# A change to a kernel

A Trainium2 kernel in raw Bass. Each change is traced through the code before it is run; then its result is given, and at the end why.

## The inputs

From the reference program:

~~~python
kernel_name = 'mk_conv_preact_d2_conv_nchw32_r4_3a4aba'
~~~

The reference program's inputs, by name, type and shape:

~~~text
x: float32 [8, 32, 128, 128]
L0_conv_weight: float32 [32, 32, 3, 3]
L0_conv_bias: float32 [32]
L1_conv_weight1: float32 [32, 32, 36]
L1_conv_weight2: float32 [32, 32, 36]
~~~

## The kernel

This version passes the check below. Parts that the changes do not touch are left out, as marked.

~~~python
from contextlib import ExitStack
import numpy as np
import concourse.bass as bass
from concourse import mybir
F32 = mybir.dt.float32
F16 = mybir.dt.float16
I32 = mybir.dt.int32
ALU = mybir.AluOpType
ACT = mybir.ActivationFunctionType
AX = mybir.AxisListType
ABSMAX = bass.bass_isa.ReduceOp.absmax
B, C, IMG = 8, 32, 128
P = 128
QUADS = 4
BLK = IMG // 2
COLS = BLK * BLK
PAD = BLK + 2
BANK = 512
ROWS = BANK // BLK
UNITS = 4
UBANKS = 2
UCOLS = UBANKS * BANK
UROWS = UBANKS * ROWS
SLOTS = 3
A_ROWS = [0, 2 * ROWS + 1, 4 * ROWS + 1, 6 * ROWS + 1, BLK]
H_ROWS = [0, ROWS + 1, 2 * ROWS + 1, 4 * ROWS + 1, 6 * ROWS + 1, BLK]
C1_BANKS = [0, 2, 4, 6, 7, 8]
C1_PARTS = len(C1_BANKS) - 1
H_PIECES = len(H_ROWS) - 1
ACT_STATS = 1
TAPS = 9
KEEP_H, KEEP_LAST_H, KEEP_Q, KEEP_A = 8, 24, 18, 22
KSIZE = 36
GN_MEMBERS = 2 * QUADS
IN_MEMBERS = QUADS
MAXV = 127.0
ROUND = 12582912.0
GN_EPS = 1e-5
IN_EPS = 1e-5
SLOPE = 0.2
WMAX_STEP = 17
ACT_SCALE = 256.0
W_SCALE = 1024.0
def disco_psi():
    h, w, cutoff, nr, nphi = 64, 64, 0.02, 6, 7
    r_max = int(np.floor(cutoff * (min(h, w) - 1)))
    iy, ix = np.meshgrid(np.arange(-r_max, r_max + 1), np.arange(-r_max, r_max + 1), indexing="ij")
    y, x = iy * (1.0 / (h - 1)), ix * (1.0 / (w - 1))
# ... lines 49 to 53 left out
    for j in range(1, nr):
        rad = np.maximum(0.0, 1.0 - np.abs(r - j * dr) / dr) * inside
        for k in range(nphi):
            d = np.abs(np.mod(phi - k * dphi + np.pi, 2.0 * np.pi) - np.pi)
            basis.append(rad * np.maximum(0.0, 1.0 - d / dphi))
    return np.stack(basis).astype(np.float32)
def shape_constants():
    p = np.arange(P)
    quad, ch = p // C, p % C
    same_group = (ch[:, None] // 2 == ch[None, :] // 2)
    same_channel = (ch[:, None] == ch[None, :])
    gn_mask = (np.arange(GN_MEMBERS)[None, :] == (quad + QUADS * (ch % 2))[:, None])
    in_mask = (np.arange(IN_MEMBERS)[None, :] == quad[:, None])
    plain, scaled = [1.0, 1.0, 1.0], [1.0, 1.0 / ACT_SCALE, 1.0 / ACT_SCALE ** 2]
    masks = np.concatenate([np.kron(gn_mask, plain), np.kron(gn_mask, scaled),
                            np.kron(in_mask, scaled), np.kron(in_mask, plain)], axis=1)
    return np.concatenate([same_group, same_channel, masks], axis=1).astype(np.float32)
def conv_block_kernel(nc, x_d, w0_d, bias_d, w12_d, const_d, out_d):
    psi = disco_psi()
    with ExitStack() as ctx:
        def sb(name, shape, dt):
            return ctx.enter_context(nc.sbuf_tensor(name, shape, dt))
        def sem(name):
            return ctx.enter_context(nc.semaphore(name))
        xs = sb("xs", [P, B * COLS], F32)
        hi = [sb(f"hi{p}", [P, PAD, PAD], F16) for p in range(2)]
        lo = [sb(f"lo{p}", [P, PAD, PAD], F16) for p in range(2)]
        wide = [sb(f"wide{p}", [P, COLS], F32) for p in range(2)]
        scaled = sb("scaled", [P, UCOLS], F32)
        kernels = scaled[0:C, :].bitcast(F16)
        k0 = kernels[:, 0:TAPS * C].rearrange("p (k o) -> p k o", o=C)
        k12 = kernels[:, TAPS * C:5 * TAPS * C].rearrange("p (v k o) -> p v k o", v=4, o=C)
        own0 = sb("own0", [P, 2, 2, C], F16)
        side0 = sb("side0", [P, 2, 2, C], F16)
        vert0 = sb("vert0", [P, 2, 2, C], F16)
        corn0 = sb("corn0", [P, 2, 2, C], F16)
        own12 = sb("own12", [P, 4, 2, 2, C], F16)
        side12 = sb("side12", [P, 4, 2, 2, C], F16)
        vert12 = sb("vert12", [P, 4, 2, 2, C], F16)
        const = sb("const", [P, 2 * P + 6 * (GN_MEMBERS + IN_MEMBERS)], F32)
        bias = sb("bias", [P, 1], F32)
# ... lines 95 to 112 left out
        STAGES = ("x", "x1", "c1", "c2")
        bn = {s: sb(f"bn_{s}", [P, UNITS * UBANKS, 6], F32) for s in STAGES[:-1]}
        bn["c2"] = sb("bn_c2_mixed", [P, 3 * ACT_STATS + 6 * UBANKS * (UNITS - ACT_STATS)], F32)
        c2_sum = sb("c2_sum", [P, ACT_STATS], F32)
        c2_square = sb("c2_square", [P, ACT_STATS], F32)
# ... lines 118 to 127 left out
        def staged(cols):
            nonlocal stage_at
            v = xs[:, stage_at:stage_at + cols]
            stage_at += cols
            return v
        w12 = staged(2 * KSIZE * C)[0:C].rearrange("p (v k o) -> p v k o", v=2, k=KSIZE)
        kern = staged(2 * TAPS * C)[0:C].rearrange("p (v k o) -> p v k o", v=2, k=TAPS)
        kern_s = staged(2 * TAPS * C)[0:C].rearrange("p (v k o) -> p v k o", v=2, k=TAPS)
        w0 = staged(TAPS * C)[0:C]
        w0_s = staged(TAPS * C)[0:C]
        ring = ctx.enter_context(nc.psum_tensor("ring", [P, SLOTS, UBANKS, BANK], F32))
        gathered_gn = ctx.enter_context(nc.psum_tensor("gathered_gn", [P, BANK], F32))
        gathered_in = ctx.enter_context(nc.psum_tensor("gathered_in", [P, BANK], F32))
        gather_ps = {s: (gathered_gn if s in ("x", "x1") else gathered_in)[:, at:at + 3 * members[s]]
                     for s, at in (("x", 0), ("x1", 0), ("c1", 0), ("c2", BANK // 2))}
        gather_w = {s: const[:, 0:P] if s in ("x", "x1") else const[:, P:2 * P] for s in STAGES}
        mask, at = {}, 2 * P
        for s in STAGES:
            mask[s] = const[:, at:at + 3 * members[s]].rearrange("p (j e) -> p j e", e=3)
            at += 3 * members[s]
        small_in = sem("small_in")
        x_in = [sem(f"x_in{par}") for par in range(2)]
        w_step = sem("w_step")
        wmax_done = sem("wmax_done")
        kernels_ready = sem("kernels_ready")
        weights_ready = sem("weights_ready")
        x_summed = sem("x_summed")
        neg_mean_done = sem("neg_mean_done")
        own_x_step = sem("own_x_step")
        gn_wide = [sem(f"gn_wide{par}") for par in range(2)]
        gn_max = sem("gn_max")
        amax_step = sem("amax_step")
        sx_done = sem("sx_done")
        q_step = sem("q_step")
        quant_known = sem("quant_known")
        stat_bn = {s: sem(f"stat_bn_{s}") for s in STAGES}
        stat_step = {s: sem(f"stat_step_{s}") for s in STAGES}
        spread_ready = {s: sem(f"spread_ready_{s}") for s in STAGES}
        gathered = {s: sem(f"gathered_{s}") for s in STAGES}
        moments_ready = {s: sem(f"moments_ready_{s}") for s in STAGES}
        pool_step = {s: sem(f"pool_step_{s}") for s in STAGES}
        centre_ready = sem("centre_ready")
        norm_ready = {s: sem(f"norm_ready_{s}") for s in STAGES}
        q_scaled = sem("q_scaled")
        q_ready = sem("q_ready")
        a_ready = sem("a_ready")
        h_norm = sem("h_norm")
        h_act = sem("h_act")
        h_ready = sem("h_ready")
        a_low = sem("a_low")
        h_low = sem("h_low")
        conv_done = [sem(f"conv{v}_done") for v in range(3)]
        x1_done = sem("x1_done")
        taken = [x1_done] + [sem(f"conv{v}_taken") for v in (1, 2)]
        c2_summed = sem("c2_summed")
        h2_norm = sem("h2_norm")
        h2_act = sem("h2_act")
        out_ready = sem("out_ready")
        stored = sem("stored")
        def hold(eng, semaphore, value):
            eng.wait_ge(semaphore, value)
            eng.nop(nofuse=True)
        def xs_cols(b, u, n=UCOLS):
            return xs[:, bass.ds(b * COLS + u * UCOLS, n)]
        def grid(ap):
            return ap.rearrange("p (r c) -> p r c", c=BLK)
        def inner(tile, u):
            return tile[:, 1 + u * UROWS:1 + (u + 1) * UROWS, 1:1 + BLK]
        def wide_u(par, u):
            return wide[par][:, u * UCOLS:(u + 1) * UCOLS]
        def rows_of(tile, r0, r1):
            return tile[:, 1 + r0:1 + r1, 1:1 + BLK]
        def wide_rows(par, r0, r1):
            return wide[par][:, r0 * BLK:r1 * BLK]
        def slot_ap(n):
            return ring[:, n % SLOTS, :, :].rearrange("p b c -> p (b c)")
        POOL_GN = [*range(2, B, 2), B - 3]
        def x_moments(par):
            return moments_x2 if par else moments["x"]
        FIRST = {1: 0, 0: 4, 2: 8}
        block = ctx.enter_context(nc.Block())
        @block.sync
        def _(sp):
            def load(b, par):
                sp.dma_start(xs_cols(b, 0, COLS), x_d[bass.ds(b, 1), :, :].rearrange("b p n -> (b p) n")
                             ).then_inc(x_in[par], 16)
            sp.dma_start(w12.rearrange("p v k o -> p (v k o)"), w12_d[:, :]).then_inc(small_in, 16)
            sp.dma_start(w0, w0_d[:, :]).then_inc(small_in, 16)
            sp.dma_start(bias[:], bias_d[:, :]).then_inc(small_in, 16)
            sp.dma_start(const[:], const_d[:, :]).then_inc(small_in, 16)
            load(0, 0)
            load(1, 1)
            with sp.Fori(0, B // 2 - 2) as i:
                for par in range(2):
                    sp.wait_ge(x_in[par], 16 * (i + 1))
                    load(2 * i + 2 + par, par)
            sp.wait_ge(kernels_ready, 1)
            for par in range(2):
                sp.wait_ge(x_in[par], 16 * (B // 2 - 1))
                load(B - 2 + par, par)
            with sp.Fori(0, B - 1) as b:
                for half in range(2):
                    sp.wait_ge(out_ready, UNITS * (b + 2) + 2 * half + 2)
                    sp.dma_start(out_d[bass.ds(b, 1), :, 2 * half * UCOLS:2 * (half + 1) * UCOLS]
                                 .rearrange("b p n -> (b p) n"),
                                 xs_cols(b, 2 * half, 2 * UCOLS)).then_inc(stored, 16)
            for u in range(UNITS):
                sp.wait_ge(out_ready, UNITS * (B + 1) + u + 1)
                sp.dma_start(out_d[B - 1, :, u * UCOLS:(u + 1) * UCOLS],
                             xs_cols(B - 1, u)).then_inc(stored, 16)
            sp.wait_ge(stored, 16 * (2 * (B - 1) + UNITS))
        @block.scalar
        def _(act):
            def assemble(kernel, own, side, vert, corn):
                k = kernel.rearrange("p (ty tx) o -> p tx ty o", ty=3)
                last = None
                for qx in range(2):
                    for qy in range(2):
                        q = slice(C * (2 * qx + qy), C * (2 * qx + qy + 1))
                        nc.scalar.copy(own[q, :, :, :], k[:, 1 - qx:3 - qx, 1 - qy:3 - qy, :])
                        dx = -1 if qx else 1
                        nc.scalar.copy(side[q, 1 - qx, :, :], k[:, 1 - dx, 1 - qy:3 - qy, :])
                        dy = -1 if qy else 1
                        last = nc.scalar.copy(vert[q, :, 1 - qy, :], k[:, 1 - qx:3 - qx, 1 - dy, :])
                        if corn is not None:
                            last = nc.scalar.copy(corn[q, 1 - qx, 1 - qy, :], k[:, 1 - dx, 1 - dy, :])
                return last
            def assemble12(v):
                return assemble(k12[:, v, :, :], own12[:, v], side12[:, v], vert12[:, v], None)
            act.wait_ge(kernels_ready, 1)
            assemble(k0, own0, side0, vert0, corn0)
            for v in range(2):
                assemble12(v)
            def gn_x(b, par):
                hold(act, norm_ready["x"], b + 1)
                hold(act, gn_max, b + 1)
                nc.scalar.activation(wide[par][:], xs_cols(b, 0, COLS), ACT.Identity,
                                     bias=gn_shift[:, bass.ds(b, 1)],
                                     scale=gn_scale[:, bass.ds(b, 1)]).then_inc(gn_wide[par], 1)
            def x_sums(b, n, par=0):
                junk = [tile[1][:, 1:1 + BLK, 1:1 + BLK] for tile in (hi, lo)]
                hold(act, x_in[par], 16 * (n + 1) if par == 0 else 16 * (B // 2))
                nc.scalar.activation(junk[0], grid(xs_cols(b, 0, COLS)), ACT.Identity, scale=-1.0 / COLS,
                                     accum_out=x_neg_mean[:, bass.ds(b, 1)]).then_inc(neg_mean_done, 1)
                hold(act, neg_mean_done, n)
                nc.scalar.activation(junk[1], grid(xs_cols(b, 0, COLS)), ACT.Square, bias=x_neg_mean[:, bass.ds(b, 1)],
                                     accum_out=x_square[:, bass.ds(b, 1)]).then_inc(x_summed, 1)
# ... lines 275 to 283 left out
            def quant_affine(b, par, u):
                if u or not isinstance(b, int) or b:
                    hold(act, q_ready, UNITS * b + u)
                nc.scalar.activation(scaled[:], xs_cols(b, u), ACT.Identity,
                                     bias=q_shift[:, bass.ds(b, 1)],
                                     scale=q_scale[:, bass.ds(b, 1)]).then_inc(q_scaled, 1)
            def take1(t, par, n):
                k0, k1 = C1_BANKS[n:n + 2]
                act.wait_ge(conv_done[1], C1_PARTS * t + n + 1)
                bank = k0 % UBANKS
                nc.scalar.copy(wide_rows(par, k0 * ROWS, k1 * ROWS),
                               ring[:, (FIRST[1] + k0 // UBANKS) % SLOTS, bank:bank + k1 - k0, :]
                               .rearrange("p b c -> p (b c)")).then_inc(taken[1], 1)
            def take2(t, par, u):
                act.wait_ge(conv_done[2], UNITS * t + u + 1)
                slot = slot_ap(FIRST[2] + u)
                if u >= ACT_STATS:
                    nc.scalar.copy(wide_u(par, u), slot).then_inc(taken[2], 1)
                    return
                nc.scalar.activation(wide_u(par, u), slot, ACT.Identity, accum_out=c2_sum[:, u:u + 1]
                                     ).then_inc(c2_summed, 1)
                hold(act, c2_summed, ACT_STATS * t + u + 1)
                nc.scalar.activation(slot, slot, ACT.Square, bias=c2_sum[:, u:u + 1], scale=-float(UCOLS),
                                     accum_out=c2_square[:, u:u + 1]).then_inc(taken[2], 1)
            def split_x1(b, par, n):
                r0, r1 = A_ROWS[n:n + 2]
                if n == 0:
                    hold(act, norm_ready["x1"], b + 1)
                hold(act, out_ready, UNITS * b + (r1 - 1) // UROWS + 1)
                x1 = xs[:, bass.ds(b * COLS + r0 * BLK, (r1 - r0) * BLK)]
                nc.scalar.activation(wide_rows(par, r0, r1), x1, ACT.Identity,
                                     bias=shift["x1"][:], scale=scale["x1"][:])
                nc.scalar.activation(rows_of(hi[par], r0, r1), grid(x1), ACT.Identity,
                                     bias=shift["x1"][:], scale=scale["x1"][:]).then_inc(a_ready, 1)
            def norm_h(t, par, n):
                if n == 0:
                    hold(act, norm_ready["c1"], t + 1)
                rows = wide_rows(par, *H_ROWS[n:n + 2])
                nc.scalar.activation(rows, rows, ACT.Identity,
                                     bias=shift["c1"][:], scale=scale["c1"][:]).then_inc(h_norm, 1)
            def high_h(t, par, n):
                r0, r1 = H_ROWS[n:n + 2]
                act.wait_ge(h_act, H_PIECES * t + n + 1)
                nc.scalar.copy(rows_of(hi[par], r0, r1), grid(wide_rows(par, r0, r1))).then_inc(h_ready, 1)
            def norm_h2(t, par, u):
                if u == 0:
                    hold(act, norm_ready["c2"], t + 1)
                nc.scalar.activation(wide_u(par, u), wide_u(par, u), ACT.Identity,
                                     bias=shift["c2"][:], scale=scale["c2"][:]).then_inc(h2_norm, 1)
            def period(t, par, before=True, now=True, after=True):
                other = 1 - par
                if before:
                    norm_h(t - 1, other, 4)
                    high_h(t - 1, other, 3)
                if after:
                    quant_affine(t + 1, other, 0)
                if before:
                    take2(t - 1, other, 0)
                    high_h(t - 1, other, 4)
                    take2(t - 1, other, 1)
                if now:
                    split_x1(t, par, 0)
                if before:
                    take2(t - 1, other, 2)
                if now:
                    split_x1(t, par, 1)
                if before:
                    take2(t - 1, other, 3)
                if now:
                    split_x1(t, par, 2)
                    split_x1(t, par, 3)
                if after:
                    quant_affine(t + 1, other, 1)
                if now:
                    take1(t, par, 0)
                if before:
                    norm_h2(t - 1, other, 0)
                if after:
                    quant_affine(t + 1, other, 2)
                if now:
                    take1(t, par, 1)
                if before:
                    norm_h2(t - 1, other, 1)
                if after:
                    quant_affine(t + 1, other, 3)
                if before:
                    norm_h2(t - 1, other, 2)
                if now:
                    for u in range(2, 5):
                        take1(t, par, u)
                    norm_h(t, par, 0)
                    norm_h(t, par, 1)
                    high_h(t, par, 0)
                    norm_h(t, par, 2)
                    high_h(t, par, 1)
                if before:
                    norm_h2(t - 1, other, 3)
                if now:
                    high_h(t, par, 2)
                    norm_h(t, par, 3)
            act.wait_ge(quant_known, 1)
            act.wait_ge(weights_ready, 1)
            period(-1, 1, before=False, now=False)
            period(0, 0, before=False)
            with act.Fori(0, B // 2 - 1) as i:
                period(2 * i + 1, 1)
                period(2 * i + 2, 0)
            period(B - 1, 1, after=False)
            period(B, 0, now=False, after=False)
        @block.gpsimd
        def _(pool):
            pool.wait_ge(w_step, WMAX_STEP)
            nc.gpsimd.partition_all_reduce(wmax_all[:], wmax[:], P, ABSMAX).then_inc(wmax_done, 1)
            def normalise(s, b, source, eps, mean_unit, scale_ap, shift_ap, offset=None):
                hold(pool, moments_ready[s], b + 1)
                nc.gpsimd.tensor_scalar(var_eps[s][:], source[:, 1:2], 1.0, eps, ALU.mult, ALU.add
# ... lines 400 to 423 left out
            def norm_x1(b):
                normalise("x1", b, moments["x1"], GN_EPS / ACT_SCALE ** 2, ACT_SCALE, scale["x1"][:], shift["x1"][:],
                          offset=bias[:])
            def norm_c(v, t):
                normalise(f"c{v}", t, moments[f"c{v}"], in_eps[:, v - 1:v], ACT_SCALE if v == 1 else 1.0,
                          scale[f"c{v}"][:], shift[f"c{v}"][:])
            def period(t, par, before=True, now=True, after=True):
                if before:
                    norm_c(1, t - 1)
                if now:
                    norm_x1(t)
                if before:
                    norm_c(2, t - 1)
# ... lines 437 to 444 left out
        def _(dve):
            steps = [0]
            def w_link(ins):
                steps[0] += 1
                ins.then_inc(w_step, 1)
                dve.wait_ge(w_step, steps[0])
            for p in range(2):
# ... lines 452 to 500 left out
            def bn_unit(s, b, u, src):
                for h in range(UBANKS):
                    ins = nc.vector.bn_stats(bn[s][:, u * UBANKS + h, :], src(h))
                if u == UNITS - 1:
                    ins.then_inc(stat_bn[s], 1)
            def spread_stats(s, b):
                hold(dve, stat_bn[s], b + 1)
                ins = nc.vector.bn_aggr(own_stat[s][:, 1:3], bn[s][:])
                ins.then_inc(stat_step[s], 1)
                if s == "x1":
                    dve.wait_ge(stat_step[s], 2 * b + 1)
# ... lines 512 to 519 left out
            def group_moments(s, b):
                hold(dve, gathered[s], b + 1)
                nc.vector.bn_aggr(moments[s][:], gather_ps[s]).then_inc(moments_ready[s], 1)
            def x_stats(b, par, i):
                hold(dve, x_in[par], 16 * (i + 1))
                for u in range(UNITS):
                    bn_unit("x", b, u, lambda h: xs[:, bass.ds(b * COLS + u * UCOLS + h * BANK, BANK)])
            def x_spread(b, bn_count):
                hold(dve, stat_bn["x"], bn_count)
                x_members(b, nc.vector.bn_aggr(own_stat["x"][:, 1:3], bn["x"][:]))
            def x_spread_sums(b, n):
                hold(dve, x_summed, n)
                nc.vector.tensor_scalar(own_stat["x"][:, 1:2], x_neg_mean[:, bass.ds(b, 1)], -1.0, None, ALU.mult)
                x_members(b, nc.vector.tensor_scalar(own_stat["x"][:, 2:3], x_square[:, bass.ds(b, 1)], 1.0 / COLS,
                                                     None, ALU.mult))
            def x_members(b, last):
                last.then_inc(own_x_step, 1)
                dve.wait_ge(own_x_step, b + 1)
                nc.vector.tensor_tensor(spread["x"][:], mask["x"],
                                        own_stat["x"][:].unsqueeze(1).to_broadcast([P, GN_MEMBERS, 3]),
                                        ALU.mult).then_inc(spread_ready["x"], 1)
            def x_group(b, par, first=False):
                hold(dve, gathered["x"], b + 1)
                if not first:
                    hold(dve, norm_ready["x"], b - 1)
                nc.vector.bn_aggr(x_moments(par)[:], gather_ps["x"]).then_inc(moments_ready["x"], 1)
            def x_max(b, par, n):
                dve.wait_ge(gn_wide[par], n)
                nc.vector.tensor_reduce(amax[:, bass.ds(b, 1)], wide[par][:], AX.X, ALU.max,
                                        apply_absolute_value=True).then_inc(gn_max, 1)
            nc.vector.memset(amax[:], 0.0).then_inc(gn_max, 1)
            dve.wait_ge(gn_max, 1)
            nc.vector.memset(amax1[:], 0.0).then_inc(gn_max, 1)
            for b in range(2):
                x_stats(b, b, 0)
                x_spread(b, b + 1)
                x_group(b, b, first=True)
            with dve.Fori(0, B // 2 - 2) as i:
                x_stats(2 * i + 3, 1, i + 1)
# ... lines 559 to 577 left out
            dve.wait_ge(q_step, 1)
            nc.vector.tensor_scalar(dequant[:], dequant[:], 1.0 / (MAXV * MAXV), None, ALU.mult)
            nc.vector.tensor_scalar(qmul[:], sx_inv[:], MAXV, None, ALU.mult).then_inc(q_step, 1)
            dve.wait_ge(q_step, 2)
            nc.vector.tensor_scalar(q_scale[:], gn_scale[:], qmul[:], None, ALU.mult).then_inc(out_ready, 2 * UNITS)
            nc.vector.tensor_scalar(q_shift[:], gn_shift[:], qmul[:], None, ALU.mult).then_inc(quant_known, 1)
            def quantise(b, par, u):
                if u == 0 and (not isinstance(b, int) or b >= 2):
                    dve.wait_ge(conv_done[2], UNITS * (b - 1))
                dve.wait_ge(q_scaled, UNITS * b + u + 1)
                nc.vector.tensor_scalar(inner(hi[par], u), grid(scaled[:]), ROUND, -ROUND,
                                        ALU.add, ALU.add).then_inc(q_ready, 1)
            def x1_unit(b, u):
                dve.wait_ge(conv_done[0], UNITS * b + u + 1)
                nc.vector.scalar_tensor_tensor(xs_cols(b, u), slot_ap(FIRST[0] + u), dequant[:], xs_cols(b, u),
                                               ALU.mult, ALU.add).then_inc(x1_done, 1)
            def x1_stats(b, u):
                hold(dve, x1_done, UNITS * b + u + 1)
                bn_unit("x1", b, u, lambda h: xs[:, bass.ds(b * COLS + u * UCOLS + h * BANK, BANK)])
            def low_part(ready, low, rows, b, par, n):
                r0, r1 = rows[n:n + 2]
                dve.wait_ge(ready, (len(rows) - 1) * b + n + 1)
                nc.vector.tensor_tensor(rows_of(lo[par], r0, r1), grid(wide_rows(par, r0, r1)),
                                        rows_of(hi[par], r0, r1), ALU.subtract).then_inc(low, 1)
            def conv1_stats(t, par, n):
                hold(dve, taken[1], C1_PARTS * t + n + 1)
                for k in range(*C1_BANKS[n:n + 2]):
                    ins = nc.vector.bn_stats(bn["c1"][:, k, :], wide_rows(par, k * ROWS, (k + 1) * ROWS))
                if n == C1_PARTS - 1:
                    ins.then_inc(stat_bn["c1"], 1)
            def conv2_stats(t, par, u):
                hold(dve, taken[2], UNITS * t + u + 1)
                if u < ACT_STATS:
                    nc.vector.tensor_scalar(bn["c2"][:, 3 * u + 1:3 * u + 2], c2_sum[:, u:u + 1], 1.0 / UCOLS, None,
                                            ALU.mult)
                    nc.vector.tensor_scalar(bn["c2"][:, 3 * u + 2:3 * u + 3], c2_square[:, u:u + 1],
                                            1.0 / UCOLS ** 2, None, ALU.mult)
                    return
                for k in range(u * UBANKS, (u + 1) * UBANKS):
                    at = 3 * ACT_STATS + 6 * (k - ACT_STATS * UBANKS)
                    ins = nc.vector.bn_stats(bn["c2"][:, at:at + 6], wide_rows(par, k * ROWS, (k + 1) * ROWS))
                if u == UNITS - 1:
                    ins.then_inc(stat_bn["c2"], 1)
            def leaky(src, done):
                nc.vector.scalar_tensor_tensor(src, src, SLOPE, src, ALU.mult, ALU.max).then_inc(done, 1)
            def leaky_h(t, par, n):
                dve.wait_ge(h_norm, H_PIECES * t + n + 1)
                leaky(wide_rows(par, *H_ROWS[n:n + 2]), h_act)
            def leaky_out(t, par, u):
                dve.wait_ge(h2_norm, UNITS * t + u + 1)
                leaky(wide_u(par, u), h2_act)
            def output(t, par, u):
                dve.wait_ge(h2_act, UNITS * t + u + 1)
                nc.vector.scalar_tensor_tensor(xs_cols(t, u), wide_u(par, u), bias[:], xs_cols(t, u),
                                               ALU.add, ALU.add).then_inc(out_ready, 1)
            def period(t, par, before=True, now=True, after=True):
                other = 1 - par
                if after:
# ... lines 636 to 638 left out
                if now:
                    low_part(a_ready, a_low, A_ROWS, t, par, 2)
                if before:
                    group_moments("c2", t - 1)
                if now:
                    low_part(a_ready, a_low, A_ROWS, t, par, 3)
                if after:
                    quantise(t + 1, other, 1)
# ... lines 647 to 677 left out
                if now:
                    low_part(h_ready, h_low, H_ROWS, t, par, 0)
                    leaky_h(t, par, 2)
                    low_part(h_ready, h_low, H_ROWS, t, par, 1)
                if after:
                    x1_stats(t + 1, 1)
                if now:
                    low_part(h_ready, h_low, H_ROWS, t, par, 2)
                    leaky_h(t, par, 3)
                if after:
                    x1_unit(t + 1, 3)
                    x1_stats(t + 1, 2)
                if now:
                    low_part(h_ready, h_low, H_ROWS, t, par, 3)
                if after:
                    x1_stats(t + 1, 3)
                if now:
                    conv2_stats(t, par, 0)
                if after:
                    spread_stats("x1", t + 1)
                if now:
                    leaky_h(t, par, 4)
                if after:
                    group_moments("x1", t + 1)
                if before:
                    leaky_out(t - 1, other, 2)
                if now:
                    low_part(h_ready, h_low, H_ROWS, t, par, 4)
                if before:
                    leaky_out(t - 1, other, 3)
                    output(t - 1, other, 2)
                if after:
                    low_part(a_ready, a_low, A_ROWS, t + 1, other, 0)
                if now:
                    conv2_stats(t, par, 1)
                if before:
                    output(t - 1, other, 3)
                if now:
                    conv2_stats(t, par, 2)
                if after:
                    low_part(a_ready, a_low, A_ROWS, t + 1, other, 1)
                if now:
                    conv2_stats(t, par, 3)
            period(-1, 1, before=False, now=False)
            period(0, 0, before=False)
            with dve.Fori(0, B // 2 - 1) as i:
                period(2 * i + 1, 1)
                period(2 * i + 2, 0)
            period(B - 1, 1, after=False)
            period(B, 0, now=False, after=False)
        @block.tensor
        def _(pe):
            def gather(s, b):
                pe.wait_ge(spread_ready[s], b + 1)
                nc.tensor.matmul(gather_ps[s], gather_w[s], spread[s][:].rearrange("p j e -> p (j e)"),
                                 start=True, stop=True).then_inc(gathered[s], 1)
            def keep_clock(v, b, n):
                wait_slot(v, b, 0)
                for _ in range(n):
                    nc.tensor.matmul(ring[:, FIRST[v] % SLOTS, 0, :], own12[:, 0].rearrange("p x y o -> p (x y o)"),
                                     own12[:].rearrange("p v x y o -> p (v x y o)"), start=True, stop=True)
            def conv_bank(dst, k, parts, corners):
                r = k * ROWS
                def window(tile, dy, dx):
                    return tile[:, 1 + dy + r:1 + dy + r + ROWS, 1 + dx:1 + dx + BLK]
                def out(a, n):
                    return dst[a:a + n, :].rearrange("p (r c) -> p r c", c=BLK)
                own_parts = [(tile, own) for tile, own, _, _ in parts]
                for n, (tile, own) in enumerate(own_parts if corners is not None else own_parts[:-1]):
                    nc.tensor.matmul(out(0, P), own.rearrange("p x y o -> p (x y o)"), window(tile, 0, 0),
                                     start=(n == 0), stop=False)
                for tile, _, side, _ in parts:
                    for px in range(2):
                        nc.tensor.matmul(out(64 * px, 64), side[:, px].rearrange("p y o -> p (y o)"),
                                         window(tile, 0, 1 if px else -1), start=False, stop=False)
                last_tile = parts[-1][0]
                for tile, _, _, vert in parts:
                    for px in range(2):
                        for py in range(2):
                            nc.tensor.matmul(out(C * (2 * px + py), C), vert[:, px, py, :],
                                             window(tile, 1 if py else -1, 0), start=False, stop=False)
                if corners is not None:
                    for px in range(2):
                        for py in range(2):
                            ins = nc.tensor.matmul(out(C * (2 * px + py), C), corners[:, px, py, :],
                                                   window(last_tile, 1 if py else -1, 1 if px else -1),
                                                   start=False, stop=True)
                else:
                    tile, own = own_parts[-1]
                    ins = nc.tensor.matmul(out(0, P), own.rearrange("p x y o -> p (x y o)"), window(tile, 0, 0),
                                           start=False, stop=True)
                return ins
            def wait_slot(v, b, u):
                t = b - 1 if v == 0 else b
                n = FIRST[v] + u - SLOTS
                if n < 0:
                    if not isinstance(t, int) or t >= 1:
                        pe.wait_ge(taken[2], UNITS * (t - 1) + UNITS + n + 1)
                elif n < FIRST[0]:
                    if not isinstance(t, int) or t >= 0:
                        pe.wait_ge(taken[1], C1_PARTS * t + C1_BANKS.index((n + 1) * UBANKS))
                elif n < FIRST[2]:
                    if isinstance(t, int) and t == B - 1:
                        pe.wait_ge(taken[1], C1_PARTS * (t + 1))
                    else:
                        pe.wait_ge(taken[0], UNITS * (t + 1) + n - FIRST[0] + 1)
                else:
                    pe.wait_ge(taken[2], UNITS * t + n - FIRST[2] + 1)
            def conv_half(v, b, par, u, h):
                if h == 0:
                    wait_slot(v, b, u)
                dst = ring[:, (FIRST[v] + u) % SLOTS, h, :]
                k = u * UBANKS + h
                if v == 0:
                    pe.wait_ge(q_ready, UNITS * b + min(u + 1 + h, UNITS))
                    ins = conv_bank(dst, k, [(hi[par], own0[:], side0[:], vert0[:])], corn0[:])
                else:
                    low, rows = (a_low, A_ROWS) if v == 1 else (h_low, H_ROWS)
                    below = min((k + 1) * ROWS, BLK - 1)
                    pe.wait_ge(low, (len(rows) - 1) * b + next(n for n in range(1, len(rows)) if rows[n] > below))
                    c = v - 1
                    ins = conv_bank(dst, k, [(hi[par], own12[:, c], side12[:, c], vert12[:, c]),
                                             (hi[par], own12[:, 2 + c], side12[:, 2 + c], vert12[:, 2 + c]),
                                             (lo[par], own12[:, c], side12[:, c], vert12[:, c])], None)
                if (k + 1 in C1_BANKS) if v == 1 else h == UBANKS - 1:
                    ins.then_inc(conv_done[v], 1)
            def period(t, par, before=True, now=True, after=True):
                other = 1 - par
                if now:
                    for k in range(0, 3):
                        conv_half(1, t, par, *divmod(k, UBANKS))
                if before:
                    gather("c2", t - 1)
                if now:
                    for k in range(3, 8):
                        conv_half(1, t, par, *divmod(k, UBANKS))
                if after:
                    for k in range(0, 3):
                        conv_half(0, t + 1, other, *divmod(k, UBANKS))
                if now:
                    gather("c1", t)
                if after:
                    for k in range(3, 8):
                        conv_half(0, t + 1, other, *divmod(k, UBANKS))
                if now:
                    keep_clock(2, t, KEEP_H if after else KEEP_LAST_H)
                    for k in range(0, 5):
                        conv_half(2, t, par, *divmod(k, UBANKS))
                if after:
                    gather("x1", t + 1)
                if now:
                    for k in range(5, 8):
                        conv_half(2, t, par, *divmod(k, UBANKS))
            with pe.Fori(0, B) as b:
                gather("x", b)
            pe.wait_ge(weights_ready, 1)
            pe.wait_ge(amax_step, 1)
            keep_clock(0, 0, KEEP_Q)
            period(-1, 1, before=False, now=False)
            pe.wait_ge(taken[0], UNITS)
            keep_clock(1, 0, KEEP_A)
            period(0, 0, before=False)
            with pe.Fori(0, B // 2 - 1) as i:
                period(2 * i + 1, 1)
                period(2 * i + 2, 0)
            period(B - 1, 1, after=False)
            period(B, 0, now=False, after=False)
def to_blocks(a):
    b = a.shape[0]
    return a.reshape(b, C, BLK, 2, BLK, 2).transpose(0, 5, 3, 1, 2, 4).reshape(b, P, COLS)
def from_blocks(a):
    b = a.shape[0]
    return a.reshape(b, 2, 2, C, BLK, BLK).transpose(0, 3, 4, 2, 5, 1).reshape(b, C, IMG, IMG)
def kernel(x, L0_conv_weight, L0_conv_bias, L1_conv_weight1, L1_conv_weight2):
    import concourse.bacc as bacc
    from concourse.bass_utils import run_bass_kernel_spmd
    def four(a):
        return np.ascontiguousarray(np.tile(a.reshape(C, -1), (QUADS, 1)))
    w0 = np.asarray(L0_conv_weight).transpose(1, 2, 3, 0)[:, ::-1, ::-1, :]
    w12 = np.stack([np.asarray(L1_conv_weight1), np.asarray(L1_conv_weight2)]).transpose(2, 0, 3, 1)
    arrays = {
        "x_dram": np.ascontiguousarray(to_blocks(np.asarray(x))),
        "w0_dram": np.ascontiguousarray(w0.reshape(C, -1)),
        "bias_dram": four(np.asarray(L0_conv_bias)),
        "w12_dram": np.ascontiguousarray(w12.reshape(C, -1)),
        "const_dram": shape_constants(),
    }
    nc = bacc.Bacc("TRN2", target_bir_lowering=False, num_devices=1)
    ins = [nc.dram_tensor(n, a.shape, mybir.dt.from_np(a.dtype), kind="ExternalInput").ap()
           for n, a in arrays.items()]
    out = nc.dram_tensor("out_dram", (B, P, COLS), F32, kind="ExternalOutput").ap()
    conv_block_kernel(nc, *ins, out)
    r = run_bass_kernel_spmd(nc, [arrays], core_ids=[0])
    return from_blocks(r.results[0]["out_dram"])
~~~

## The check

Each version is built for the chip and then run in the instruction-level simulator with its race detector on. The run must end, and the outputs must be finite and agree with the reference within bounds. A version can fail by a data race, a semaphore race, a deadlock, NaN or inf, wrong values, a read of memory that it has not written, or a refusal by the build. The simulator fills memory that was never written with NaN and refuses most reads of bytes that still belong to an earlier tile. The race detector takes semaphore waits and drains, with what follows from them, as order. Queue order serves between TensorE's matmuls and transposes, except in the row-tile case below; on another engine it does not order a compute instruction's write after an earlier compute instruction's read, whatever the distance. It also counts as data races, when nothing orders them, two engines on one PSUM bank and 32-partition quadrant, reads included; two matmuls from different row tiles of one tiling mode into one bank and quadrant; and two Pool instructions in which different Q7 cores both read or both write the same 16 partitions, the cores being counted from each operand's start partition. A wait on an engine's compute instruction covers its earlier compute instructions. Most reads of SBUF or PSUM bytes last written under another tensor's name are refused, padding included.

## Change 1, to the kernel above

~~~diff
--- before.py
+++ after.py
@@ -736,36 +736,48 @@
                 for _ in range(n):
                     nc.tensor.matmul(ring[:, FIRST[v] % SLOTS, 0, :], own12[:, 0].rearrange("p x y o -> p (x y o)"),
                                      own12[:].rearrange("p v x y o -> p (v x y o)"), start=True, stop=True)
-            def conv_bank(dst, k, parts, corners):
+            def window(tile, k, dy, dx, q0=0, n=P):
                 r = k * ROWS
-                def window(tile, dy, dx):
-                    return tile[:, 1 + dy + r:1 + dy + r + ROWS, 1 + dx:1 + dx + BLK]
-                def out(a, n):
-                    return dst[a:a + n, :].rearrange("p (r c) -> p r c", c=BLK)
-                own_parts = [(tile, own) for tile, own, _, _ in parts]
-                for n, (tile, own) in enumerate(own_parts if corners is not None else own_parts[:-1]):
-                    nc.tensor.matmul(out(0, P), own.rearrange("p x y o -> p (x y o)"), window(tile, 0, 0),
-                                     start=(n == 0), stop=False)
-                for tile, _, side, _ in parts:
-                    for px in range(2):
-                        nc.tensor.matmul(out(64 * px, 64), side[:, px].rearrange("p y o -> p (y o)"),
-                                         window(tile, 0, 1 if px else -1), start=False, stop=False)
-                last_tile = parts[-1][0]
-                for tile, _, _, vert in parts:
+                return tile[q0:q0 + n, 1 + dy + r:1 + dy + r + ROWS, 1 + dx:1 + dx + BLK]
+            def bank_out(u, v, h, a, n):
+                return ring[a:a + n, (FIRST[v] + u) % SLOTS, h, :].rearrange("p (r c) -> p r c", c=BLK)
+            def own_banks(v, u, parts, start, stop):
+                for h in range(UBANKS):
+                    for n, (tile, own) in enumerate(parts):
+                        ins = nc.tensor.matmul(bank_out(u, v, h, 0, P), own.rearrange("p x y o -> p (x y o)"),
+                                               window(tile, u * UBANKS + h, 0, 0), start=start and n == 0,
+                                               stop=stop and n == len(parts) - 1)
+                return ins
+            def cross_rows(v, u, c, par, hs, start, stop):
+                hv = 1 - hs
+                terms = [(hi[par], c), (hi[par], 2 + c), (lo[par], c)]
+                for n, (tile, w) in enumerate(terms):
+                    first, last = start and n == 0, stop and n == len(terms) - 1
                     for px in range(2):
                         for py in range(2):
-                            nc.tensor.matmul(out(C * (2 * px + py), C), vert[:, px, py, :],
-                                             window(tile, 1 if py else -1, 0), start=False, stop=False)
-                if corners is not None:
+                            q0 = 64 * (1 - px)
+                            nc.tensor.matmul(bank_out(u, v, hs, C * (2 * px + py), C),
+                                             side12[q0:q0 + 64, w, px, py, :],
+                                             window(tile, u * UBANKS + hs, 0, 1 if px else -1, q0, 64),
+                                             start=first, stop=last)
                     for px in range(2):
                         for py in range(2):
-                            ins = nc.tensor.matmul(out(C * (2 * px + py), C), corners[:, px, py, :],
-                                                   window(last_tile, 1 if py else -1, 1 if px else -1),
-                                                   start=False, stop=True)
-                else:
-                    tile, own = own_parts[-1]
-                    ins = nc.tensor.matmul(out(0, P), own.rearrange("p x y o -> p (x y o)"), window(tile, 0, 0),
-                                           start=False, stop=True)
+                            q0 = 64 * px
+                            ins = nc.tensor.matmul(bank_out(u, v, hv, C * (2 * px + py), C),
+                                                   vert12[q0:q0 + 64, w, px, py, :],
+                                                   window(tile, u * UBANKS + hv, 1 if py else -1, 0, q0, 64),
+                                                   start=first, stop=last)
+                return ins
+            def cross_columns(u, par):
+                for h in range(UBANKS):
+                    k = u * UBANKS + h
+                    for part in range(3):
+                        for px in range(2):
+                            for py in range(2):
+                                dx, dy = (1 if px else -1), (1 if py else -1)
+                                w, dy, dx = ((side0, 0, dx), (vert0, dy, 0), (corn0, dy, dx))[part]
+                                ins = nc.tensor.matmul(bank_out(u, 0, h, C * (2 * px + py), C), w[:, px, py, :],
+                                                       window(hi[par], k, dy, dx), start=False, stop=part == 2)
                 return ins
             def wait_slot(v, b, u):
                 t = b - 1 if v == 0 else b
@@ -783,51 +795,47 @@
                         pe.wait_ge(taken[0], UNITS * (t + 1) + n - FIRST[0] + 1)
                 else:
                     pe.wait_ge(taken[2], UNITS * t + n - FIRST[2] + 1)
-            def conv_half(v, b, par, u, h):
-                if h == 0:
-                    wait_slot(v, b, u)
-                dst = ring[:, (FIRST[v] + u) % SLOTS, h, :]
-                k = u * UBANKS + h
+            def conv_unit(v, b, par, u):
+                wait_slot(v, b, u)
                 if v == 0:
-                    pe.wait_ge(q_ready, UNITS * b + min(u + 1 + h, UNITS))
-                    ins = conv_bank(dst, k, [(hi[par], own0[:], side0[:], vert0[:])], corn0[:])
-                else:
-                    low, rows = (a_low, A_ROWS) if v == 1 else (h_low, H_ROWS)
-                    below = min((k + 1) * ROWS, BLK - 1)
-                    pe.wait_ge(low, (len(rows) - 1) * b + next(n for n in range(1, len(rows)) if rows[n] > below))
-                    c = v - 1
-                    ins = conv_bank(dst, k, [(hi[par], own12[:, c], side12[:, c], vert12[:, c]),
-                                             (hi[par], own12[:, 2 + c], side12[:, 2 + c], vert12[:, 2 + c]),
-                                             (lo[par], own12[:, c], side12[:, c], vert12[:, c])], None)
-                if (k + 1 in C1_BANKS) if v == 1 else h == UBANKS - 1:
-                    ins.then_inc(conv_done[v], 1)
+                    pe.wait_ge(q_ready, UNITS * b + min(u + 2, UNITS))
+                    own_banks(0, u, [(hi[par], own0[:])], True, False)
+                    cross_columns(u, par).then_inc(conv_done[0], 1)
+                    return
+                low, rows = (a_low, A_ROWS) if v == 1 else (h_low, H_ROWS)
+                below = min((u + 1) * UROWS, BLK - 1)
+                pe.wait_ge(low, (len(rows) - 1) * b + next(n for n in range(1, len(rows)) if rows[n] > below))
+                c = v - 1
+                cross_rows(v, u, c, par, 0, True, False)
+                own_banks(v, u, [(hi[par], own12[:, c]), (hi[par], own12[:, 2 + c]), (lo[par], own12[:, c])],
+                          False, False)
+                parts_done = sum(u * UBANKS < k <= (u + 1) * UBANKS for k in C1_BANKS) if v == 1 else 1
+                cross_rows(v, u, c, par, 1, False, True).then_inc(conv_done[v], parts_done)
             def period(t, par, before=True, now=True, after=True):
                 other = 1 - par
                 if now:
-                    for k in range(0, 3):
-                        conv_half(1, t, par, *divmod(k, UBANKS))
+                    conv_unit(1, t, par, 0)
                 if before:
                     gather("c2", t - 1)
                 if now:
-                    for k in range(3, 8):
-                        conv_half(1, t, par, *divmod(k, UBANKS))
-                if after:
-                    for k in range(0, 3):
-                        conv_half(0, t + 1, other, *divmod(k, UBANKS))
+                    for u in range(1, UNITS):
+                        conv_unit(1, t, par, u)
+                if after:
+                    conv_unit(0, t + 1, other, 0)
                 if now:
                     gather("c1", t)
                 if after:
-                    for k in range(3, 8):
-                        conv_half(0, t + 1, other, *divmod(k, UBANKS))
+                    for u in range(1, UNITS):
+                        conv_unit(0, t + 1, other, u)
                 if now:
                     keep_clock(2, t, KEEP_H if after else KEEP_LAST_H)
-                    for k in range(0, 5):
-                        conv_half(2, t, par, *divmod(k, UBANKS))
+                    for u in range(0, 2):
+                        conv_unit(2, t, par, u)
                 if after:
                     gather("x1", t + 1)
                 if now:
-                    for k in range(5, 8):
-                        conv_half(2, t, par, *divmod(k, UBANKS))
+                    for u in range(2, UNITS):
+                        conv_unit(2, t, par, u)
             with pe.Fori(0, B) as b:
                 gather("x", b)
             pe.wait_ge(weights_ready, 1)
~~~

### Trace

1. The diff, hunk by hunk.
- `conv_bank` is replaced by `window`, `bank_out`, `own_banks`, `cross_rows` and `cross_columns`. They touch `ring`, `hi`, `lo`, `own0/side0/vert0/corn0`, `own12/side12/vert12`, and the start and stop flags.
- `conv_half` becomes `conv_unit`: one wait set per two-bank unit, and `conv_done[1]` raised by `parts_done`.
- The tensor-queue `period` places the gathers at unit boundaries instead of after k=2, 2 and 4.

2. Weight halves for conv 1 and 2. The old code contracted over 128 partitions with `side[:, px]` and `vert[:, px, py, :]`; the new one takes 64. Are terms lost? `side[q, 1 - qx, :, :]` fills px only from quads with qx = 1-px, that is partitions `64*(1-px)` to +63, and `q0 = 64 * (1 - px)` matches. `vert[q, :, 1 - qy, :] = k[:, 1 - qx:3 - qx, 1 - dy, :]` fills both px. For px=0, py=0 it fills quads 1 and 3 (partitions 32-63 and 96-127), while the new slice takes 0-63. Quad 3 seems to be dropped.

3. What does quad 3 hold there? qx=1 gives tx = 0 for px=0, and qy=1 gives dy=-1, hence ty=2. That is tap (2,0), a corner. `disco_psi` has `r_max = floor(0.02*63) = 1`, and a diagonal radius of 1.414/63 = 0.0224, above the cutoff 0.02; `* inside` multiplies the radial part. The lines computing `inside` are left out. The printed passing code calls `assemble(..., None)` for conv 1 and 2 and omits all corner blocks, which is correct only when corner taps are zero. For qx=px, tx=1 and the term stays. So the dropped vert rows carry only corner taps, and their residual versions at index 2+c are zero as well.

4. Coverage per bank. Call hs=0: side into bank 0, vert into bank 1. `own_banks` covers both. Call hs=1: side into bank 1, vert into bank 0. Each call runs the terms (hi,c), (hi,2+c), (lo,c), the same three as before. Every bank gets side, own and vert once per term. For conv 0, `cross_columns` gives side, vert and corner per quadrant at full K=128; splitting side from M=64 to two M=32 keeps the same columns. The tuple assigned to `w, dy, dx` is built before the names change.

5. Accumulation flags. In the first call, n=0 has start=True. The four (px,py) go to quadrants 0,1,2,3 of bank 0 for side and of bank 1 for vert. Does one start clear another's sum? PSUM Partial Sum Buffer in the Trainium skill says the clear covers the bank times the quadrants written. Each M=32 output is exactly one quadrant, so the eight starts touch eight distinct regions. All later writes use start=False on set bits and columns (512 each). `own_banks(0,...)` starts each bank at n==0 with M=128. Stops fall on the last term of the second call, once per bank and quadrant.

6. Row tiles. Rows 0-63 and 64-127 are different row tiles of one mode. In call hs=0, bank 0: px=0 has q0=64 into quadrants 0,1; px=1 has q0=0 into quadrants 2,3. Bank 1 (vert): px=0 q0=0 into 0,1; px=1 q0=64 into 2,3. Within the call, all three terms keep that pairing, so no bank-quadrant sees two row tiles.
In call hs=1, bank 0 gets vert: q0=0 into quadrants 0,1, which earlier got q0=64. Is that a collision? Between them stand six full-array matmuls of `own_banks`, three into each bank with K=128 and M=128. They belong to another tiling mode, write the same bank and quadrants, and use every row. Queue order holds from the q0=64 side matmul to the full one and from that to the q0=0 vert matmul. The conflict rule names row tiles of one mode; the pair is ordered through the full matmul. This rests on the detector following that chain, the least certain point so far.

7. Slot reuse across units. Unit 0 ends in its slot's banks; unit 1 starts in the next slot, so hs=1 of one and hs=0 of the next never share a bank. In the loop's periods the same slot returns three units later, after `wait_slot` on the reader, whose own wait on `conv_done` covers the earlier matmuls. `keep_clock` writes bank 0 of the unit's slot at full size, after the same wait.

8. Operand legality. Stationary `side12[q0:q0+64, w, px, py, :]` is [64,32], moving is [64,8,64] = 512 columns from the same start partition 0 or 64, output starts at 0/32/64/96. The Trainium skill's TensorE page allows row groups and column groups as 32-strip masks and ties the positions to operand starts. Every byte read is a subset of what the old full-partition matmuls read from the same tensors, so no new byte is first read here.

9. Waits for conv 1. UROWS=16, below = 16, 32, 48, 63; `A_ROWS` = 0,17,33,49,64 gives 1,2,3,4. Window rows reach 16(u+1), covered. For conv 2, `H_ROWS` = 0,9,17,33,49,64 gives 2,3,4,5; covered. For conv 0, `min(u + 2, UNITS)` gives 2,3,4,4: unit 0 needs row 16, from quantise unit 1, covered.

10. `conv_done[1]` counts. Edges 2,4,6,7,8: unit 0 counts {2}=1, unit 1 {4}=1, unit 2 {6}=1, unit 3 {7,8}=2; total 5 = C1_PARTS. `take1` n=3 waits 5t+4 and passes at 5t+5, after both banks of unit 3. Only one queue raises it, and the increment sits on the last matmul. An increment above 1 already occurs with `then_inc(out_ready, 2 * UNITS)`.

11. Does the coarser grain close a cycle? Conv 1 unit 3: n=0, waits `taken[1]` 5t+1, from `take1(t,0)`, which needs unit 0 and `quant_affine(t+1,1)`, which needs quantise(t+1,0); that waits conv 2 of period t-1. No loop. Conv 0 unit 0 waits taken 5t+2 and q_ready 4(t+1)+2, while quantise 1 stands in the vector queue ahead of the conv 1 statistics. Its first bank formerly needed one q piece, but `x1_unit` was released only at h=1, which already needed two.

12. Gathers. `gather("c2", t-1)` and `gather("c1", t)` now stand behind fewer matmuls than before (2 banks instead of 3), so no dependence is added ahead of them. `gather("x1", t+1)` stands behind conv 2 units 0,1, needing h_low 5t+3 and `taken[0]` 4(t+1)+3. The vector queue issues `low_part(...,2)` before `group_moments("x1", t+1)`, so it does not wait on itself. Unit 2 after the gather needs h_low 5t+4 from `low_part(...,3)`, also earlier. Unit 3 needs 5t+5, issued after group_moments, which by then has its gather. On the scalar queue `take2(t,1)` follows `high_h(t,4)`, whose `leaky_h(t,4)` precedes group_moments. Part of the vector `period` is left out, but its order is unchanged and each gather comes no later than before.

13. Overwrites of `hi` and `lo`. `high_h` writes after `norm_ready["c1"]`, hence after every conv 1 part was taken, covering all reads. `quantise` waits `conv_done[2]` 4(b-1), reached only by the last instruction of conv 2 of sample b-2. `split_x1` follows normalisation over all of conv 0. Since `conv_done` moved onto the last matmul of each unit, all the new reads are covered.

14. Weighing. Arithmetic, flags, counts and waits close. The riskiest new access is the q0=0 vert matmul into a bank and quadrant where a q0=64 side matmul wrote; the `own_banks(v, u, ...)` call between the two `cross_rows` calls closes it. Should that chain not count as order, a data race would be the first failure. The forecast is a pass.

Verdict before the run: it passes the check (chance of passing: 82 in 100).

### Result

The version failed with a data race.

~~~text
PsumBankConflict: PSUM bank conflict (core 0): PE WRITE(ring) and the earlier PE WRITE(ring) both use PSUM bank 1, partitions 0-31, and nothing orders them: the earlier instruction is PE instruction #174 and engine PE is only synchronized with PE instructions through #131. PSUM collision: two Tensor Engine matmuls from different row tiles (stationary operands at SBUF partitions 0 and 64, tiling mode 64x32) write the same PSUM bank quadrant (partitions 0-31 and 0-31) without ordering. The PE array runs different row tiles of one tiling mode concurrently; on trn2 this is NRT error 1004 (PSUM_COLLISION) at 4 or more fp32 columns per matmul and silently wrong sums at 1-2 columns.
Prior Instruction I-2291 :  PE Matmult out=[dt.float32@ring_set+512:[[3072, 32], [1, 512]]] in=[dt.float16@lo0_set+529:[[4356, 64], [66, 8], [1, 64]], dt.float16@vert12_set:[[512, 64], [1, 32]]] start_tensor_calc=False stop_tensor_calc=False tile_size=(64, 32) tile_position=(0, 0) 
Current Instruction I-2301 :  PE Matmult out=[dt.float32@ring_set+512:[[3072, 32], [1, 512]]] in=[dt.float16@hi0_set+279378:[[4356, 64], [66, 8], [1, 64]], dt.float16@side12_set+32768:[[512, 64], [1, 32]]] start_tensor_calc=False stop_tensor_calc=False tile_size=(64, 32) tile_position=(64, 0) 
~~~

## Trying a fix

Step 14 names this possibility. In bank 1, partitions 0-31, I-2291 (`vert12`, SBUF partition 0, #174) meets I-2301 (`side12`, partition 64) beyond `own_banks`; queue order does not serve there, and PE is synchronized only through #131. A completion wait between the calls orders both banks and keeps the row tiles.

~~~diff
--- before.py
+++ after.py
@@ -178,4 +178,5 @@
         h_low = sem("h_low")
         conv_done = [sem(f"conv{v}_done") for v in range(3)]
+        cross_done = {v: sem(f"cross{v}_done") for v in (1, 2)}
         x1_done = sem("x1_done")
         taken = [x1_done] + [sem(f"conv{v}_taken") for v in (1, 2)]
@@ -807,7 +808,8 @@
                 pe.wait_ge(low, (len(rows) - 1) * b + next(n for n in range(1, len(rows)) if rows[n] > below))
                 c = v - 1
-                cross_rows(v, u, c, par, 0, True, False)
+                cross_rows(v, u, c, par, 0, True, False).then_inc(cross_done[v], 1)
                 own_banks(v, u, [(hi[par], own12[:, c]), (hi[par], own12[:, 2 + c]), (lo[par], own12[:, c])],
                           False, False)
+                pe.wait_ge(cross_done[v], UNITS * b + u + 1)
                 parts_done = sum(u * UBANKS < k <= (u + 1) * UBANKS for k in C1_BANKS) if v == 1 else 1
                 cross_rows(v, u, c, par, 1, False, True).then_inc(conv_done[v], parts_done)
~~~

The increment sits on the last matmul of the first `cross_rows`, and a wait on it covers its earlier ones, so neither bank meets two unordered row tiles. Each conv raises its own count once per unit, giving `UNITS * b + u + 1`; the producer stands earlier in the same queue, so no cycle arises. Slot reuse remains ordered as before, in the loop's periods by `wait_slot`. The remaining risk is two more semaphores or a later fault in counts or values that this one hid. Chance of passing: 86 in 100.

The patched version passed the check.

The run confirms that a completion wait between the two `cross_rows` calls removes the race, and that the counts close; the patched version was not run on a chip. It cures the fault and keeps the 64-row halves. It gives up free issue of the second call: those matmuls stand behind the first call's completion. The wait does not cover `own_banks`; an increment on that call's last matmul would also order the halves.

## Why change 1 failed

The check's own text decides the case: queue order serves between TensorE instructions except across row tiles, and waits and drains count as order. Before the change, every matmul of `conv_bank` contracted over all 128 partitions from partition 0, so no two row tiles met.

Chip harm is unclear. The message gives error 1004 for this kind of pair. The Trainium skill's TensorE page has matmuls start and end in program order while matmuls on different tiles overlap. No run here shows whether the full-array matmuls in between would keep the two apart.

The trace in hindsight. Step 6 went wrong. It met the right hazard, saying bank 0 "gets vert: q0=0 into quadrants 0,1, which earlier got q0=64", and closed it with "the pair is ordered through the full matmul". That assumed that two queue-order links compose into an order between row tiles. Between the two `cross_rows` calls the failing version has neither a wait nor a drain, so the rule showed the fault before the run.

Step 6 also followed only bank 0 in the second call. With hs=1 the side loop writes bank 1 first, with q0=64 over the earlier vert at q0=0, and that is the reported pair.

Step 14 named the mirror case, a q0=0 vert over an earlier q0=64 side, as the riskiest and allowed that it might be a data race, yet let `own_banks` close it. The patched version leaves steps 5, 9 and 10 as they were, and their start regions, thresholds and `parts_done` total of 5 hold.

To carry over. When a change splits the contraction into row tiles, such as 64-row halves, list for each PSUM bank and quadrant the row tile of every matmul, and require a semaphore wait or drain between any two different row tiles of one tiling mode. Full-array matmuls queued in between do not count as that order for this checker.
